# A change to a kernel

A Trainium2 kernel in raw Bass. Each change is traced through the code before it is run; then its result is given, and at the end why.

## The inputs

From the reference program:

~~~python
kernel_name = 'mk_prb_d1_jaxref_r4_1e84d6'
_drawn_inputs = setup_inputs
def setup_inputs(seed: int=0):
    np.random.seed(seed)
    _w = jnp.asarray
    def _L0_attn_setup():
        import jax, jax.numpy as jnp
        import numpy as np
        N_HEADS = 16
        HEAD_DIM = 64
        ROPE_THETA = 10000.0
        EPS = 1e-06
        def _rmsnorm(x, w):
            rms = jnp.sqrt(jnp.mean(jnp.square(x), axis=-1, keepdims=True) + EPS)
            return x / rms * w
        def _rope(x, cos, sin):
            x1, x2 = jnp.split(x, 2, axis=-1)
            return jnp.concatenate([x1 * cos - x2 * sin, x1 * sin + x2 * cos], axis=-1)
        key = jax.random.key(seed)
        ks = jax.random.split(key, 3)
        B, T, C = (2, 512, 256)
        x = jax.random.normal(ks[0], (B, T, C), dtype=jnp.float32)
        wqkv = jax.random.normal(ks[1], (3 * N_HEADS * HEAD_DIM, C), dtype=jnp.float32) * C ** (-0.5)
        wo = jax.random.normal(ks[2], (C, N_HEADS * HEAD_DIM), dtype=jnp.float32) * (N_HEADS * HEAD_DIM) ** (-0.5)
        q_norm_w = jnp.ones((HEAD_DIM,), dtype=jnp.float32)
        k_norm_w = jnp.ones((HEAD_DIM,), dtype=jnp.float32)
        return {'x': x, 'wqkv': wqkv, 'wo': wo, 'q_norm_w': q_norm_w, 'k_norm_w': k_norm_w}
    _L0_attn_in = _L0_attn_setup()
    def _L0_ffn_setup():
        import jax, jax.numpy as jnp
        import numpy as np
        B, S, H, E = (2, 2048, 256, 8)
        SCALE = 0.5
        key = jax.random.key(seed)
        k1, k2 = jax.random.split(key)
        x = jax.random.normal(k1, (B, S, H), dtype=jnp.float32)
        gate_w = jax.random.normal(k2, (E, H), dtype=jnp.float32) * 0.02
        coeff = SCALE * (1.0 + 0.05 * jnp.arange(E, dtype=jnp.float32))
        expert_w = coeff[:, None, None] * jnp.eye(H, dtype=jnp.float32)
        return {'x': x, 'gate_w': gate_w, 'expert_w': expert_w}
    _L0_ffn_in = _L0_ffn_setup()
    _d = {'L0_attn_x': _L0_attn_in['x'], 'L0_attn_wqkv': _L0_attn_in['wqkv'], 'L0_attn_wo': _L0_attn_in['wo'], 'L0_attn_q_norm_w': _L0_attn_in['q_norm_w'], 'L0_attn_k_norm_w': _L0_attn_in['k_norm_w'], 'L0_ffn_gate_w': _L0_ffn_in['gate_w'], 'L0_ffn_expert_w': _L0_ffn_in['expert_w']}
    _x0 = _d['L0_attn_x']
    _d['L0_attn_x'] = jax.random.normal(jax.random.fold_in(jax.random.key(seed), 1), (16, 512, 256), dtype=_x0.dtype)
    del _x0
    return _d
def setup_inputs(seed=0):
    import zlib
    import numpy as np
    out = dict(_drawn_inputs(seed))
    spreads = {'L0_attn_q_norm_w': (1.0, 0.6), 'L0_attn_k_norm_w': (1.0, 0.6)}
    factors = {}
    for name, (base, spread) in spreads.items():
        noise = np.random.default_rng([zlib.crc32(name.encode()), seed]).standard_normal(out[name].shape)
        drawn = base * np.exp(spread * noise) if base else spread * noise
        out[name] = jnp.asarray(drawn.astype(out[name].dtype))
    for name, factor in factors.items():
        out[name] = (out[name] * factor).astype(out[name].dtype)
    return out
~~~

## The kernel

This version passes the check below. Parts that the changes do not touch are left out, as marked.

~~~python
from contextlib import ExitStack
from functools import lru_cache
import numpy as np
import concourse.bass as bass
from concourse import mybir
from concourse.alu_op_type import AluOpType as ALU
ACT = mybir.ActivationFunctionType
AX = mybir.AxisListType
F32 = mybir.dt.float32
F32R = mybir.dt.float32r
BF16 = mybir.dt.bfloat16
U32 = mybir.dt.uint32
I32 = mybir.dt.int32
P = 128
HEADS = 16
D = 64
HEADS_OF_PAIR = 2
PAIRS = HEADS // HEADS_OF_PAIR
SCALE = D ** -0.5
RMS_EPS = 1e-6
LN_EPS = 1e-5
MASKED = -1e30
TERMS = ((0, 0), (0, 1), (1, 0))
ITEMS = (1, 3, 2, 0)
BANKS = 4
GROUP = 2
DEPTH = 3
LAST = (1, 1, 1, 2, 2, 2, 3, 3, 3, 4, 4, 4, 5, 5, 5)
STATS_PAIR = 3
NORM_PAIR = 4
XT_PAIR = 6
START_PAIR = 1
CHOOSE_PAIR = 7
# ... lines 34 to 39 left out
def block_program(nc, x, wqkv_t, wo_t, norm_w, rope_cos, rope_sin, expert_t, out):
    B, T, C = x.shape
    NT = T // P
    NC = C // P
    E = expert_t.shape[2]
    PW = 2 * D
    U = B * PAIRS
    G = B // GROUP
    GT = GROUP * NT
    NS = GT + E - 1
# ... lines 50 to 52 left out
    with ExitStack() as ctx:
        def sb(name, shape, dt=F32):
            return ctx.enter_context(nc.sbuf_tensor(name, shape, dt))
        def sem(name):
            return ctx.enter_context(nc.semaphore(name))
# ... lines 58 to 62 left out
        ident = sb("ident", [P, P])
# ... lines 64 to 72 left out
        before = sb("before", [P, E, E])
# ... lines 74 to 103 left out
        y_rows_s = sb("y_rows_s", [P, 2, C])
# ... lines 105 to 108 left out
        qk_rot = sb("qk_rot", [P, NT, 2 * PW])
# ... lines 110 to 121 left out
        w_dram = nc.dram_tensor("w_dram", [E, P, 2, NC, C], F32).ap()
        x_dram = [nc.dram_tensor(f"x_dram{n}", [NS * P, C], F32).ap() for n in range(2)]
        y_dram = [nc.dram_tensor(f"y_dram{n}", [NS * P, C], F32).ap() for n in range(2)]
        ps_s = [ctx.enter_context(nc.psum_tensor(f"ps_s{i}", [P, 2, 512], F32)) for i in range(2)]
        ps_g = [ctx.enter_context(nc.psum_tensor(f"ps_g{i}", [P, 512], F32)) for i in range(BANKS)]
# ... lines 127 to 135 left out
        s_w_free = sem("s_w_free")
# ... lines 137 to 151 left out
        s_qk_t = sem("s_qk_t")
        s_qk_hi = sem("s_qk_hi")
        s_qk_lo = sem("s_qk_lo")
# ... lines 155 to 186 left out
        s_ys = sem("s_ys")
# ... lines 188 to 196 left out
        def live(u):
            return 0 <= u < U
        def pair_of(u):
            return u % PAIRS
        def batch_of(u):
            return u // PAIRS
        def gate_cols(u):
            return E if pair_of(u) == 0 else 0
        def tile(t):
            return slice(t * P, (t + 1) * P)
        def width(k):
            return (ITEMS[k] + 1) * P
        def turns_x(u):
            return pair_of(u) == XT_PAIR and 0 <= batch_of(u) and batch_of(u) + 1 < B
        def ranks_in(u):
            return batch_of(u) // GROUP if live(u) and u % (GROUP * PAIRS) == PAIRS - 1 else None
        def slots_in(u):
            if u >= U - PAIRS:
                return ranks_in(u - 1)
            return ranks_in(u - 2)
        @lru_cache(None)
        def sorted_tiles(u):
            found = []
            for g in range(G):
                for s in range(NS):
                    if u == (U - 6 + LAST[s] if g == G - 1 else min(U - 6, g * GROUP * PAIRS + 13 + s)):
                        found.append(g * NS + s)
            return tuple(found)
        def tiles_now(u):
            return sorted_tiles(u) if u >= U - 6 else ()
        def tiles_before(u):
            return sorted_tiles(u - 1) if u - 1 < U - 6 else ()
        def back_in(u):
# ... lines 230 to 234 left out
        def added_in(u):
            for b in range(B):
                g, half = divmod(b, GROUP)
                last = U + 1 + half if g == G - 1 else min(U, g * GROUP * PAIRS + (31 if g < G - 2 else 29) + 3 * half)
                if u == last:
                    return b, (0, 1) if last >= U else (1,)
                if u == last - 1 and last < U:
                    return b, (0,)
            return None
        def projection(u):
            if not 3 <= u < U + 3:
                return None
            return divmod(u - 3, 2)
# ... lines 248 to 251 left out
        def pt_parts(k):
            return ((0, 2),) if narrow(k) else ((0, 1), (1, 2))
        def pt_count(u, k, part):
            return len(pt_parts(k)) * u + part + 1
        @lru_cache(None)
        def uses(u):
            found = []
            now = tiles_now(u)
            if live(u):
                found += ["s"]
            found += [f"ex{i}" for i in tiles_before(u)]
            if live(u - 1):
                found += ["pt3.0"]
            found += [f"xs{i}" for i in sorted_tiles(u)[0:2]]
            if turns_x(u):
                found += ["xt0", "xt1", "o", "qkv0"]
            else:
                found += ["o"] * live(u - 1) + ["qkv0"] * live(u + 2)
            found += [f"ex{i}" for i in now[0:1]] + [f"xs{i}" for i in now[2:3]]
            if live(u + 2):
                found += ["qkv1"]
            if live(u):
                found += ["pt1.0"]
            if projection(u):
                found += ["proj"]
            if ranks_in(u) is not None:
                found += ["rank"]
            found += [f"ex{i}" for i in now[1:3]]
            if live(u):
                found += ["pt0.0", "pt1.1"]
            if live(u + 1):
                found += ["kt", "qt"]
            if live(u + 2):
                found += ["qkv2", "qkv3"]
            if live(u):
                found += ["pt2.0", "pt2.1"]
            return tuple(found)
        @lru_cache(None)
        def uses_until(u):
            return NC if u < -1 else uses_until(u - 1) + len(uses(u - 1))
        def g_bank(u, use):
            return (uses_until(u) + uses(u).index(use)) % BANKS
        def qkv_bank(u, t):
            return g_bank(u - 2, f"qkv{t}")
        def qk_bank(u, n):
            return g_bank(u - 1, ("kt", "qt")[n])
        def pt_bank(u, k, part):
            return g_bank(u + 1 if k == 3 else u, f"pt{k}.{part}")
        def score_ps(u, k):
            if k == 0:
                return ps_g[g_bank(u, "s")][:, :].rearrange("p (h w) -> p h w", h=HEADS_OF_PAIR)
# ... lines 303 to 308 left out
        def scatters(u):
            for n in range(3):
                g = slots_in(u - 1 - n)
                if g is not None and g < G - 1:
                    return g, range(3 * n, min(3 * n + 3, GT))
            for n in range(3):
                g = slots_in(u - n)
                if g == G - 1:
                    return g, range(3 * n, min(3 * n + 3, GT))
            return None
        def gathers(u):
# ... lines 320 to 331 left out
        def loads(i, of=2):
            return 16 * (i // of + 1)
        STAGES = (0, 1, 2, 4, 6, PAIRS)
# ... lines 335 to 337 left out
        def weight_chunks():
            stop = [E * (p > 0) + p * 3 * PW for p in STAGES]
            one, two = stop[1], 3 * PW
            places = ((0, 0), (0, one), (0, 2 * one), (0, 2 * one + two), (1, 0), (1, 2 * two),
                      (2, 0), (3, 0), (4, 0), (2, 0))
            for n, (to, at) in enumerate(places):
                c, first, last = n % NC, stop[n // NC], stop[n // NC + 1]
                yield w_qkv[:, :, c, first:last], wqkv_t[:, c, first:last], staged[to][:, at:at + last - first]
# ... lines 346 to 417 left out
        def _(pool):
# ... lines 419 to 454 left out
            def row_deviations(b):
                pool.wait_ge(s_var_pool, b + 1)
                pool.tensor_tensor(ln_rstd[:, :], ln_ve[:, :], neg_half[:, 0, :], ALU.pow).then_inc(s_rstd_dve, 1)
# ... lines 458 to 490 left out
            def split_weights(n):
                pool.wait_ge(s_split_hi, n + 1)
                pool.tensor_tensor(w_out[:, 1, n, :], wo_raw[:, n, :], w_out[:, 0, n, :].bitcast(F32), ALU.subtract)\
                    .then_inc(s_wo_split, 1)
                pool.tensor_tensor(w_tile[:, n % 2, 1, :, :], we_raw[:, n % 2, :, :], w_tile[:, n % 2, 0, :, :].bitcast(F32),
                                   ALU.subtract).then_inc(s_we_split, 1)
            def find_tiles(g):
                def own(r):
                    r.then_inc(s_pool_self, 1)
                    pool.wait_ge(s_pool_self, seen(s_pool_self))
                pool.wait_ge(s_passed, g + 1)
                for n in (4, 2, 1):
                    own(pool.tensor_tensor(passed[:, :, 0:n], passed[:, :, 0:n], passed[:, :, n:2 * n], ALU.add))
                own(pool.tensor_scalar(tile_expert[:, :], passed[:, :, 0], float(E - 1), None, ALU.min))
                pool.tensor_copy(tile_expert_i[:, g % 2, :], tile_expert[:, :]).then_inc(s_tiles, 1)
            def start_rows(b, half):
# ... lines 507 to 511 left out
                if b == 1 and half == 0:
                    pool.wait_ge(s_w_free, 10)
                pool.tensor_tensor(acc[:, b % 4, rows, :], xin[:, rows, :], xn[:, b % GROUP, rows, :], ALU.add)\
                    .then_inc(s_x_free, 1)
            def unit(u):
# ... lines 517 to 523 left out
                    gather_rows(b, ts)
                if live(u):
                    pool.wait_ge(s_scaled_prob[1], u + 1)
                if live(u) and pair_of(u) == STATS_PAIR and batch_of(u) + 1 < B:
                    row_deviations(batch_of(u) + 1)
                if 0 <= u < E:
                    split_weights(u)
                if live(u) and pair_of(u) in (0, START_PAIR):
                    start_rows(batch_of(u), pair_of(u))
                found = ranks_in(u - 3) if u >= U - PAIRS else ranks_in(u - 2)
                if found is not None:
                    find_tiles(found)
                if live(u + 2):
                    if live(u + 1):
                        pool.wait_ge(s_qk_t, 2 * (u + 2))
                    rotate(u + 2, 0)
                    rotate(u + 2, 1)
# ... lines 541 to 555 left out
        def _(act):
            def take_xt(b):
                for c in range(NC):
                    act.wait_ge(s_xt, NC * b + c + 1)
                    act.activation(xn_t[:, 0, c, :], ps_g[xt_bank(b, c)][:, :], ACT.Copy).then_inc(s_xt_hi, 1)
            def take_qkv(u, t):
                gate = gate_cols(u)
                ps = ps_g[qkv_bank(u, t)][:, gate:]
                n = NT * u + t
                act.wait_ge(s_qkv, n + 1)
                if n >= 2:
                    act.wait_ge(s_sums, n - 1)
                act.activation(qk_sq[:, t % 2, :, 0:D], ps[:, 0:2 * PW].rearrange("p (n d) -> p n d", d=D), ACT.Square)
                if gate:
                    act.activation(scores_g[:, t, :], ps_g[qkv_bank(u, t)][:, 0:E], ACT.Copy).then_inc(s_gate, 1)
                if u >= 3:
                    act.wait_ge(s_o, u - 2)
                act.activation(v[:, u % 3, t, :], ps[:, 2 * PW:3 * PW], ACT.Copy).then_inc(s_v, 1)
            def take_qk(u, n):
                act.wait_ge(s_qk_t, 2 * u + n + 1)
                act.activation((k_t, q_t)[n][:, 0, :], ps_g[qk_bank(u, n)][:, :], ACT.Copy).then_inc(s_qk_hi, 1)
# ... lines 577 to 589 left out
            def take_pt(u, k, part):
                i, w = ITEMS[k], width(k)
                h0, h1 = pt_parts(k)[part]
                act.wait_ge(s_pt[k], pt_count(u, k, part))
                act.activation(prob_t[:, h0:h1, 0:i + 1, tile(i)],
                               ps_g[pt_bank(u, k, part)][:, 0:(h1 - h0) * w].rearrange("p (h j q) -> p h j q", h=h1 - h0, q=P),
                               ACT.Copy).then_inc(s_prob_t[k], 1)
            def scale_probs(u, k):
                w = width(k)
                act.wait_ge(s_inv[k // 2], u + 1)
                for h in range(HEADS_OF_PAIR):
                    r = act.activation(prob[:, h, prob_at(k):prob_at(k) + w], prob[:, h, prob_at(k):prob_at(k) + w], ACT.Copy,
                                       scale=sum_inv[:, k, h:h + 1])
                r.then_inc(s_scaled_prob[k], 1)
            def split_weights(n):
                act.wait_ge(s_wo_loaded, 16)
                act.activation(w_out[:, 0, n, :], wo_raw[:, n, :], ACT.Copy)
                act.wait_ge(s_we_loaded[n % 2], loads(n))
                if n >= 2:
                    act.wait_ge(s_we_stored[n % 2], loads(n - 2))
                act.activation(w_tile[:, n % 2, 0, :, :], we_raw[:, n % 2, :, :], ACT.Copy).then_inc(s_split_hi, 1)
            def take_o(u):
                act.wait_ge(s_o, u + 1)
                act.activation(o_t[:, 0, u % 4, :], ps_g[g_bank(u + 1, "o")][:, :], ACT.Copy).then_inc(s_o_hi, 1)
            def take_xs(u, i):
                act.wait_ge(s_xs_t, i + 1)
                act.activation(x_cols_s[:, i % DEPTH, 0, :, :].rearrange("p c t -> p (c t)"), ps_g[g_bank(u, f"xs{i}")][:, 0:C],
                               ACT.Copy).then_inc(s_xs_hi, 1)
            def take_ys(u, i):
                act.wait_ge(s_expert, i + 1)
                if i >= 2:
                    act.wait_ge(s_y_stored[i % 2], loads(i - 2))
                act.activation(y_rows_s[:, i % 2, :], ps_g[g_bank(u, f"ex{i}")][:, 0:C], ACT.Copy).then_inc(s_ys, 1)
            def unit(u):
                now = tiles_now(u)
                if live(u - 1):
                    take_pt(u - 1, 2, 1)
                    scale_probs(u - 1, 3)
                if 0 <= u < 4:
                    high_weights(6 + u)
                if 0 <= u < E:
                    split_weights(u)
                if live(u):
                    softmax(u, 0)
                for i in tiles_before(u):
                    take_ys(u, i)
                if live(u - 1):
                    take_pt(u - 1, 3, 0)
                if turns_x(u):
                    for i in sorted_tiles(u):
                        take_xs(u, i)
                    take_xt(batch_of(u) + 1)
                if live(u):
                    softmax(u, 1)
                for i in sorted_tiles(u)[0:2] if not turns_x(u) else ():
                    take_xs(u, i)
                if live(u):
                    softmax(u, 3)
                if live(u - 1):
                    take_o(u - 1)
                if live(u + 2):
                    take_qkv(u + 2, 0)
                for i in now[0:1]:
                    take_ys(u, i)
                for i in now[2:3]:
                    take_xs(u, i)
                if live(u):
                    scale_probs(u, 0)
                if live(u + 2):
                    take_qkv(u + 2, 1)
                if live(u):
                    if u == 0:
                        act.wait_ge(s_w_free, 4)
                    take_pt(u, 1, 0)
                    softmax(u, 2)
                for i in now[1:3]:
                    take_ys(u, i)
                if live(u):
                    take_pt(u, 0, 0)
                if live(u + 1):
                    take_qk(u + 1, 0)
                if live(u):
                    take_pt(u, 1, 1)
                if live(u + 1):
                    take_qk(u + 1, 1)
                if u == -1:
                    high_weights(4)
                    high_weights(5)
                if live(u + 2):
                    take_qkv(u + 2, 2)
                    take_qkv(u + 2, 3)
                if live(u):
                    take_pt(u, 2, 0)
            def high_weights(n):
                dst, src, raw = tuple(weight_chunks())[n]
                act.wait_ge(w_loaded[n], 16)
                act.activation(dst[:, 0, :], raw, ACT.Copy).then_inc(s_w_hi, 1)
# ... lines 687 to 694 left out
        def _(pe):
            until = [() for _ in range(BANKS)]
            def bank(i, *released):
                for sem, n in until[i]:
                    pe.wait_ge(sem, n)
                until[i] = released
                return ps_g[i]
            def product(ps, lhs, rhs, parts):
                for c in parts:
                    for a, b in TERMS:
# ... lines 705 to 707 left out
            def transpose_xn(b):
                pe.wait_ge(s_xn_pe, b + 1)
                for c in range(NC):
                    ps = bank(xt_bank(b, c), (s_xt_lo, NC * b + c + 1))
                    for t in range(NT):
                        r = pe.transpose(ps[:, tile(t)], xn[:, b % GROUP, t, tile(c)], ident[:, :])
                    r.then_inc(s_xt, 1)
            def qkv(u, t):
                b, gate = batch_of(u), gate_cols(u)
                at = E - gate + pair_of(u) * 3 * PW
                if pair_of(u) == 0 and t == 0:
                    pe.wait_ge(s_xt_lo, NC * (b + 1))
                if u in STAGES[1:-1] and t == 0:
                    pe.wait_ge(s_w_free, 2 * STAGES.index(u) + 2)
                n = NT * u + t
                product(bank(qkv_bank(u, t), (s_products, n + 1))[:, 0:gate + 3 * PW], lambda a, c: xn_t[:, a, c, tile(t)],
                        lambda w, c: w_qkv[:, w, c, at:at + gate + 3 * PW], range(NC)).then_inc(s_qkv, 1)
            def transpose_xs(u, i):
                pe.wait_ge(s_xs_loaded[i % DEPTH], loads(i, DEPTH))
                ps = bank(g_bank(u, f"xs{i}"), (s_xs_lo, i + 1))
                for c in range(NC):
                    r = pe.transpose(ps[:, tile(c)], x_rows_s[:, i % DEPTH, tile(c)], ident[:, :])
                r.then_inc(s_xs_t, 1)
            def expert(u, i):
                pe.wait_ge(s_xs_lo, i + 1)
                pe.wait_ge(s_w_tile[i % DEPTH], loads(i, DEPTH))
                product(bank(g_bank(u, f"ex{i}"), (s_ys, i + 1))[:, 0:C], lambda a, c: x_cols_s[:, i % DEPTH, a, c, :],
                        lambda w, c: w_tile[:, i % DEPTH, w, c, :], range(NC)).then_inc(s_expert, 1)
            def ranks(u):
                g, n = ranks_in(u), (GT + 1) * E
                pe.wait_ge(s_onehot, GROUP * (g + 1))
                ps = bank(g_bank(u, "rank"), (s_rank_taken, g + 1))
                pe.matmul(ps[:, 0:n], tri_b[:, :], onehot_b[:, :], start=True, stop=False, skip_group_check=True)
                for back in range(1, GT + 1):
                    r = pe.matmul(ps[:, back * E:n], ones_b[:, :], onehot_b[:, 0:n - back * E], start=False,
                                  stop=(back == GT), skip_group_check=True)
                r.then_inc(s_rank, 1)
            def project(u):
                group, half = projection(u)
                pe.wait_ge(s_o_lo, 2 * group + 2)
                pe.wait_ge(s_wo_split, pair_of(2 * group) + 2)
                ps = bank(g_bank(u, "proj"), (s_proj_added, u - 2))
                for t in (2 * half, 2 * half + 1):
                    r = product(ps[:, (t % 2) * C:(t % 2 + 1) * C], lambda a, n: o_t[:, a, (2 * group + n) % 4, tile(t)],
                                lambda w, n: w_out[:, w, pair_of(2 * group + n), :], range(2))
                r.then_inc(s_proj, 1)
            def transpose_qk(u):
                pe.wait_ge(s_scaled, u + 1)
                for n in range(2):
                    ps = bank(qk_bank(u, n), (s_qk_lo, 2 * u + n + 1))
                    for t in range(NT):
                        r = pe.transpose(ps[:, tile(t)], qk_rot[:, t, tile(1 - n)], ident[:, :])
                    r.then_inc(s_qk_t, 1)
            def scores(u):
                pe.wait_ge(s_qk_lo, 2 * (u + 1))
                if u >= 1:
                    for k in range(NT):
                        pe.wait_ge(s_prob[k], u)
                bank(g_bank(u, "s"), (s_prob[0], u + 1))
                def mask(h, k, half, first):
# ... lines 768 to 806 left out
            def transpose_probs(u, k, part):
                h0, h1 = pt_parts(k)[part]
                pe.wait_ge(s_scaled_prob[k], u + 1)
                ps = bank(pt_bank(u, k, part), (s_prob_t[k], pt_count(u, k, part)))
                for h in range(h0, h1):
                    for j in range(ITEMS[k] + 1):
                        r = pe.transpose(ps[:, tile((h - h0) * (ITEMS[k] + 1) + j)],
                                         prob[:, h, prob_at(k) + j * P:prob_at(k) + (j + 1) * P], ident[:, :])
                r.then_inc(s_pt[k], 1)
            def values(u):
                for k in range(NT):
                    pe.wait_ge(s_prob_t[k], pt_count(u, k, len(pt_parts(k)) - 1))
                ps = bank(g_bank(u + 1, "o"), (s_o_lo, u + 1))
                for j in range(NT):
                    for h in range(HEADS_OF_PAIR):
                        rows = slice(h * D, (h + 1) * D)
                        r = pe.matmul(ps[rows, j * P:], v[:, u % 3, j, rows], prob_t[:, h, j, j * P:],
                                      start=(j == 0), stop=(j == NT - 1), skip_group_check=True)
                r.then_inc(s_o, 1)
            def unit(u):
                now = tiles_now(u)
                if live(u):
                    scores(u)
                for i in tiles_before(u):
                    expert(u, i)
                if live(u - 1):
                    transpose_probs(u - 1, 3, 0)
                for i in sorted_tiles(u)[0:2]:
                    transpose_xs(u, i)
                if turns_x(u):
                    transpose_xn(batch_of(u) + 1)
                if live(u - 1):
                    values(u - 1)
                if live(u + 2):
                    qkv(u + 2, 0)
                for i in now[0:1]:
                    expert(u, i)
                for i in now[2:3]:
                    transpose_xs(u, i)
                if live(u + 2):
                    qkv(u + 2, 1)
                if live(u):
                    transpose_probs(u, 1, 0)
                if projection(u):
                    project(u)
                if ranks_in(u) is not None:
                    ranks(u)
                for i in now[1:3]:
                    expert(u, i)
                if live(u):
                    transpose_probs(u, 0, 0)
                    transpose_probs(u, 1, 1)
                if live(u + 1):
                    transpose_qk(u + 1)
                if live(u + 2):
                    qkv(u + 2, 2)
                    qkv(u + 2, 3)
                if live(u):
                    transpose_probs(u, 2, 0)
                    transpose_probs(u, 2, 1)
            pe.wait_ge(s_masks_pe, 1)
            transpose_xn(0)
            pe.wait_ge(s_w_free, 2)
            for u in units:
                unit(u)
        @block.vector
        def _(dve):
# ... lines 874 to 883 left out
            def row_means(b):
                for t in range(NT):
                    r = dve.bn_aggr(ln_mv[:, t, :], ln_stat[:, t, :])
                own(r)
                dve.tensor_scalar(ln_ve[:, :], ln_mv[:, :, 1], LN_EPS, None, ALU.add).then_inc(s_var_pool, 1)
            def normalise_x(b, ts):
                if ts.start == 0:
                    dve.wait_ge(s_rstd_dve, b + 1)
                    if b == 1:
                        dve.wait_ge(s_zeroed, 32)
                    if b >= GROUP:
                        dve.wait_ge(s_scattered[b % GROUP], 16 * NT * (b // GROUP))
                for t in ts:
                    r = dve.tensor_scalar(xn[:, b % GROUP, t, :], xin[:, t, :], ln_mv[:, t, 0:1], ln_rstd[:, t:t + 1],
                                          ALU.subtract, ALU.mult)
                if ts.stop == NT:
                    r.then_inc(s_xn_pe, 1)
            def take_xt(b):
                for c in range(NC):
                    dve.wait_ge(s_xt_hi, NC * b + c + 1)
                    dve.tensor_tensor(xn_t[:, 1, c, :], ps_g[xt_bank(b, c)][:, :],
                                      xn_t[:, 0, c, :].bitcast(F32), ALU.subtract).then_inc(s_xt_lo, 1)
# ... lines 906 to 918 left out
            def take_rank(u):
                g = ranks_in(u)
                dve.wait_ge(s_rank, g + 1)
                dve.tensor_copy(rank[:, :, :].rearrange("p t e -> p (t e)"), ps_g[g_bank(u, "rank")][:, 0:(GT + 1) * E])\
                    .then_inc(s_rank_taken, 1)
            def find_first(g):
                dve.wait_ge(s_rank_taken, g + 1)
                if g >= 1:
                    dve.wait_ge(s_tiles, g)
                own(dve.tensor_tensor(filled[:, :, :], rank[:, GT, :].unsqueeze(2).to_broadcast([P, E, GT]),
                                      thresholds[:, :].unsqueeze(1).to_broadcast([P, E, GT]), ALU.is_gt))
                own(dve.tensor_reduce(tiles_of_e[:, :], filled[:, :, :], AX.X, ALU.add))
                own(dve.tensor_tensor(earlier[:, :, :], before[:, :, :], tiles_of_e[:, :].unsqueeze(1).to_broadcast([P, E, E]),
                                      ALU.mult))
                own(dve.tensor_reduce(first_tile[:, :], earlier[:, :, :], AX.X, ALU.add))
            def find_slots(g):
                own(dve.scalar_tensor_tensor(slot_of_e[:, :, :], first_tile[:, :].unsqueeze(1).to_broadcast([P, GT, E]),
                                             float(P), rank[:, 0:GT, :], ALU.mult, ALU.add))
                own(dve.tensor_tensor(slot_of_e[:, :, :], slot_of_e[:, :, :], onehot[:, :, :], ALU.mult))
                own(dve.tensor_reduce(slot[:, :], slot_of_e[:, :, :], AX.X, ALU.add))
                dve.tensor_copy(slot_i[:, g % 2, :], slot[:, :]).then_inc(s_slots, 1)
            def find_passed(g):
                own(dve.tensor_tensor(end_tile[:, :], first_tile[:, :], tiles_of_e[:, :], ALU.add))
                dve.tensor_tensor(passed[:, :, :], tile_no[:, :].unsqueeze(2).to_broadcast([P, NS, E]),
                                  end_tile[:, :].unsqueeze(1).to_broadcast([P, NS, E]), ALU.is_ge).then_inc(s_passed, 1)
            def take_xs(u, i):
                dve.wait_ge(s_xs_hi, i + 1)
                dve.tensor_tensor(x_cols_s[:, i % DEPTH, 1, :, :].rearrange("p c t -> p (c t)"),
                                  ps_g[g_bank(u, f"xs{i}")][:, 0:C],
                                  x_cols_s[:, i % DEPTH, 0, :, :].rearrange("p c t -> p (c t)").bitcast(F32), ALU.subtract)\
                    .then_inc(s_xs_lo, 1)
# ... lines 950 to 955 left out
            def rope_products(u, t):
                n, gate = NT * u + t, gate_cols(u)
                dve.wait_ge(s_v, n + 1)
                if n >= 2:
                    dve.wait_ge(s_rot, n - 1)
                src = ps_g[qkv_bank(u, t)][:, gate:gate + 2 * PW].rearrange("p (n h d) -> p n h d", n=2, h=2)
                for dst, table in ((qk_cos, t_cos), (qk_sin, t_sin)):
                    r = dve.tensor_tensor(dst[:, t % 2, :].rearrange("p (n h d) -> p n h d", n=2, h=2), src,
                                          table[:, t, :, :].unsqueeze(2).to_broadcast([P, 2, 2, D]), ALU.mult)
                r.then_inc(s_products, 1)
                dve.tensor_reduce(ss[:, t, :], qk_sq[:, t % 2, :, :], AX.X, ALU.add).then_inc(s_sums, 1)
            def take_qk(u):
                for n, dst in enumerate((k_t, q_t)):
                    dve.wait_ge(s_qk_hi, 2 * u + n + 1)
                    dve.tensor_tensor(dst[:, 1, :], ps_g[qk_bank(u, n)][:, :], dst[:, 0, :].bitcast(F32), ALU.subtract)\
                        .then_inc(s_qk_lo, 1)
            def row_max(u, k):
                dve.wait_ge(s_scores[k], u + 1)
                if k >= 2:
                    dve.wait_ge(s_scores[5 - k], u + 1)
                dve.tensor_reduce(neg_max[:, ITEMS[k], :], score_ps(u, k), AX.X, ALU.max, negate=True).then_inc(s_max[k], 1)
            def scale_probs(u, n):
                for k in (2 * n, 2 * n + 1):
                    dve.wait_ge(s_prob[k], u + 1)
                dve.reciprocal(sum_inv[:, 2 * n:2 * n + 2, :], row_sum[:, u % 2, 2 * n:2 * n + 2, :]).then_inc(s_inv[n], 1)
                dve.wait_ge(s_inv[n], u + 1)
                for k in (2 * n, 2 * n + 1):
                    if not narrow(k):
                        w = width(k)
                        for h in range(HEADS_OF_PAIR):
                            r = dve.tensor_scalar(prob[:, h, prob_at(k):prob_at(k) + w], prob[:, h, prob_at(k):prob_at(k) + w],
                                                  sum_inv[:, k, h:h + 1], None, ALU.mult)
                        r.then_inc(s_scaled_prob[k], 1)
            def take_o(u):
                dve.wait_ge(s_o_hi, u + 1)
                dve.tensor_tensor(o_t[:, 1, u % 4, :], ps_g[g_bank(u + 1, "o")][:, :], o_t[:, 0, u % 4, :].bitcast(F32), ALU.subtract)\
                    .then_inc(s_o_lo, 1)
            def take_projection(u):
                group, half = projection(u)
                b, i = batch_of(2 * group), g_bank(u, "proj")
                rows = slice(2 * half, 2 * half + 2)
                dve.wait_ge(s_proj, u - 2)
                if pair_of(2 * group) == 0:
                    dve.wait_ge(s_x_free, 2 * b + half + 1)
                if u >= 5:
                    dve.wait_ge(s_proj_added, u - 4)
                dve.tensor_tensor(acc[:, b % 4, rows, :], ps_g[i][:, :].rearrange("p (t c) -> p t c", c=C),
                                  acc[:, b % 4, rows, :], ALU.add).then_inc(s_proj_added, 1)
            def unit(u):
# ... lines 1005 to 1007 left out
                if live(u):
                    row_max(u, 0)
                    row_max(u, 1)
                    row_max(u, 3)
                    row_max(u, 2)
                if turns_x(u):
                    for i in sorted_tiles(u):
                        take_xs(u, i)
                    take_xt(batch_of(u) + 1)
                if 0 <= u < 4:
                    low_weights(6 + u)
                if live(u) and batch_of(u) + 1 < B:
                    b = batch_of(u) + 1
# ... lines 1021 to 1026 left out
                        normalise_x(b, range(0, 2))
                    if pair_of(u) == NORM_PAIR + 1:
                        normalise_x(b, range(2, NT))
                    if pair_of(u) == CHOOSE_PAIR:
                        choose(b)
                if u == 1:
                    choose(0)
                if slots_in(u) == G - 1:
                    find_first(G - 1)
                    find_slots(G - 1)
                    find_passed(G - 1)
                elif slots_in(u) is not None and slots_in(u) < G - 1:
                    find_slots(slots_in(u))
                    find_passed(slots_in(u))
                if ranks_in(u - 1) is not None and ranks_in(u - 1) < G - 1:
                    find_first(ranks_in(u - 1))
                if live(u):
                    scale_probs(u, 0)
                for i in sorted_tiles(u)[0:2] if not turns_x(u) else ():
                    take_xs(u, i)
                if live(u - 1):
                    take_o(u - 1)
                if live(u + 2):
                    rope_products(u + 2, 0)
                for i in now[2:3]:
                    take_xs(u, i)
                if live(u + 2):
                    rope_products(u + 2, 1)
                if projection(u):
                    take_projection(u)
                if ranks_in(u) is not None:
                    take_rank(u)
                if added_in(u):
                    b, halves = added_in(u)
                    for half in halves:
                        add_experts(b, half)
                if live(u):
                    scale_probs(u, 1)
                if live(u + 1):
                    take_qk(u + 1)
                if u == -1:
                    low_weights(4)
                    low_weights(5)
                if live(u + 2):
                    rope_products(u + 2, 2)
            def low_weights(n):
                dst, src, raw = tuple(weight_chunks())[n]
                dve.wait_ge(s_w_hi, n + 1)
                dve.tensor_tensor(dst[:, 1, :], raw, dst[:, 0, :].bitcast(F32), ALU.subtract)\
                    .then_inc(s_w_free, 1)
            dve.wait_ge(s_x_first, 16)
            row_stats(0, range(NT))
# ... lines 1079 to 1097 left out
def kernel(**inputs):
# ... lines 1099 to 1101 left out
    B, T, C = x.shape
# ... lines 1103 to 1121 left out
    args = [nc.dram_tensor(k, a.shape, mybir.dt.from_np(a.dtype), kind="ExternalInput").ap() for k, a in arrays.items()]
    args.append(nc.dram_tensor("out", x.shape, F32, kind="ExternalOutput").ap())
# ... lines 1124 to 1127 left out
~~~

## The check

Each version is built for the chip and then run in the instruction-level simulator with its race detector on. The run must end, and the outputs must be finite and agree with the reference within bounds. A version can fail by a data race, a semaphore race, a deadlock, NaN or inf, wrong values, a read of memory that it has not written, or a refusal by the build. The simulator fills memory that was never written with NaN and refuses most reads of bytes that still belong to an earlier tile.

## Change 1, to the kernel above

~~~diff
--- before.py
+++ after.py
@@ -209,11 +209,13 @@
         def turns_x(u):
             return pair_of(u) == XT_PAIR and 0 <= batch_of(u) and batch_of(u) + 1 < B
         def ranks_in(u):
-            return batch_of(u) // GROUP if live(u) and u % (GROUP * PAIRS) == PAIRS - 1 else None
+            if u == U - PAIRS - 1:
+                return G - 1
+            return batch_of(u) // GROUP if live(u) and u % (GROUP * PAIRS) == PAIRS and u < U - PAIRS else None
+        def first_in(u):
+            return ranks_in(u)
         def slots_in(u):
-            if u >= U - PAIRS:
-                return ranks_in(u - 1)
-            return ranks_in(u - 2)
+            return G - 1 if u == U - PAIRS - 1 else ranks_in(u - 1) if u < U - PAIRS - 1 else None
         @lru_cache(None)
         def sorted_tiles(u):
             found = []
@@ -259,32 +261,44 @@
             now = tiles_now(u)
             if live(u):
                 found += ["s"]
-            found += [f"ex{i}" for i in tiles_before(u)]
             if live(u - 1):
-                found += ["pt3.0"]
-            found += [f"xs{i}" for i in sorted_tiles(u)[0:2]]
+                found += ["o"]
             if turns_x(u):
-                found += ["xt0", "xt1", "o", "qkv0"]
+                found += ["xt0", "xt1", "proj"] + [f"ex{i}" for i in tiles_before(u)] + ["qkv0", "qkv1", "pt1.0"]
             else:
-                found += ["o"] * live(u - 1) + ["qkv0"] * live(u + 2)
-            found += [f"ex{i}" for i in now[0:1]] + [f"xs{i}" for i in now[2:3]]
-            if live(u + 2):
-                found += ["qkv1"]
-            if live(u):
-                found += ["pt1.0"]
-            if projection(u):
-                found += ["proj"]
+                found += [f"xs{i}" for i in now[0:2]]
+                if live(u + 2):
+                    found += ["qkv0", "qkv1"]
+                if live(u):
+                    found += ["pt1.0"]
+                if projection(u):
+                    found += ["proj"]
             if ranks_in(u) is not None:
                 found += ["rank"]
+            if now:
+                found += [f"ex{i}" for i in tiles_before(u)]
+            found += [f"ex{i}" for i in now[0:1]] + [f"xs{i}" for i in now[2:3]]
+            if live(u):
+                found += ["pt0.0"]
+            if not turns_x(u) and not now:
+                found += [f"ex{i}" for i in tiles_before(u)]
+            if live(u + 1):
+                found += ["kt"]
+            if live(u):
+                found += ["pt1.1"]
+            if live(u + 1):
+                found += ["qt"]
             found += [f"ex{i}" for i in now[1:3]]
-            if live(u):
-                found += ["pt0.0", "pt1.1"]
-            if live(u + 1):
-                found += ["kt", "qt"]
             if live(u + 2):
-                found += ["qkv2", "qkv3"]
+                found += ["qkv2"]
             if live(u):
                 found += ["pt2.0", "pt2.1"]
+            if live(u + 2):
+                found += ["qkv3"]
+            if live(u):
+                found += ["pt3.0"]
+            if not now:
+                found += [f"xs{i}" for i in sorted_tiles(u)]
             return tuple(found)
         @lru_cache(None)
         def uses_until(u):
@@ -296,7 +310,7 @@
         def qk_bank(u, n):
             return g_bank(u - 1, ("kt", "qt")[n])
         def pt_bank(u, k, part):
-            return g_bank(u + 1 if k == 3 else u, f"pt{k}.{part}")
+            return g_bank(u, f"pt{k}.{part}")
         def score_ps(u, k):
             if k == 0:
                 return ps_g[g_bank(u, "s")][:, :].rearrange("p (h w) -> p h w", h=HEADS_OF_PAIR)
@@ -309,11 +323,7 @@
         def scatters(u):
             for n in range(3):
                 g = slots_in(u - 1 - n)
-                if g is not None and g < G - 1:
-                    return g, range(3 * n, min(3 * n + 3, GT))
-            for n in range(3):
-                g = slots_in(u - n)
-                if g == G - 1:
+                if g is not None:
                     return g, range(3 * n, min(3 * n + 3, GT))
             return None
         def gathers(u):
@@ -524,15 +534,14 @@
                     gather_rows(b, ts)
                 if live(u):
                     pool.wait_ge(s_scaled_prob[1], u + 1)
-                if live(u) and pair_of(u) == STATS_PAIR and batch_of(u) + 1 < B:
+                if live(u) and pair_of(u) == NORM_PAIR and batch_of(u) + 1 < B:
                     row_deviations(batch_of(u) + 1)
                 if 0 <= u < E:
                     split_weights(u)
                 if live(u) and pair_of(u) in (0, START_PAIR):
                     start_rows(batch_of(u), pair_of(u))
-                found = ranks_in(u - 3) if u >= U - PAIRS else ranks_in(u - 2)
-                if found is not None:
-                    find_tiles(found)
+                if ranks_in(u - 2) is not None:
+                    find_tiles(ranks_in(u - 2))
                 if live(u + 2):
                     if live(u + 1):
                         pool.wait_ge(s_qk_t, 2 * (u + 2))
@@ -623,63 +632,72 @@
             def unit(u):
                 now = tiles_now(u)
                 if live(u - 1):
-                    take_pt(u - 1, 2, 1)
-                    scale_probs(u - 1, 3)
+                    take_pt(u - 1, 3, 0)
+                if not tiles_now(u - 1):
+                    for i in sorted_tiles(u - 1):
+                        take_xs(u - 1, i)
                 if 0 <= u < 4:
                     high_weights(6 + u)
                 if 0 <= u < E:
                     split_weights(u)
                 if live(u):
                     softmax(u, 0)
-                for i in tiles_before(u):
-                    take_ys(u, i)
-                if live(u - 1):
-                    take_pt(u - 1, 3, 0)
-                if turns_x(u):
-                    for i in sorted_tiles(u):
-                        take_xs(u, i)
-                    take_xt(batch_of(u) + 1)
-                if live(u):
                     softmax(u, 1)
-                for i in sorted_tiles(u)[0:2] if not turns_x(u) else ():
-                    take_xs(u, i)
-                if live(u):
-                    softmax(u, 3)
                 if live(u - 1):
                     take_o(u - 1)
+                for i in now[0:2]:
+                    take_xs(u, i)
+                if turns_x(u):
+                    take_xt(batch_of(u) + 1)
+                if live(u):
+                    scale_probs(u, 0)
+                if turns_x(u):
+                    softmax(u, 3)
+                    softmax(u, 2)
+                    for i in tiles_before(u):
+                        take_ys(u, i)
                 if live(u + 2):
                     take_qkv(u + 2, 0)
+                    take_qkv(u + 2, 1)
+                if live(u) and not turns_x(u):
+                    softmax(u, 3)
+                if live(u):
+                    if u == 0:
+                        act.wait_ge(s_w_free, 4)
+                    take_pt(u, 1, 0)
+                if live(u) and not turns_x(u):
+                    softmax(u, 2)
+                if now:
+                    for i in tiles_before(u):
+                        take_ys(u, i)
                 for i in now[0:1]:
                     take_ys(u, i)
                 for i in now[2:3]:
                     take_xs(u, i)
                 if live(u):
-                    scale_probs(u, 0)
-                if live(u + 2):
-                    take_qkv(u + 2, 1)
-                if live(u):
-                    if u == 0:
-                        act.wait_ge(s_w_free, 4)
-                    take_pt(u, 1, 0)
-                    softmax(u, 2)
-                for i in now[1:3]:
-                    take_ys(u, i)
-                if live(u):
                     take_pt(u, 0, 0)
+                if not turns_x(u) and not now:
+                    for i in tiles_before(u):
+                        take_ys(u, i)
                 if live(u + 1):
                     take_qk(u + 1, 0)
                 if live(u):
                     take_pt(u, 1, 1)
                 if live(u + 1):
                     take_qk(u + 1, 1)
+                for i in now[1:3]:
+                    take_ys(u, i)
                 if u == -1:
                     high_weights(4)
                     high_weights(5)
                 if live(u + 2):
                     take_qkv(u + 2, 2)
+                if live(u):
+                    scale_probs(u, 3)
+                    take_pt(u, 2, 0)
+                    take_pt(u, 2, 1)
+                if live(u + 2):
                     take_qkv(u + 2, 3)
-                if live(u):
-                    take_pt(u, 2, 0)
             def high_weights(n):
                 dst, src, raw = tuple(weight_chunks())[n]
                 act.wait_ge(w_loaded[n], 16)
@@ -751,13 +769,12 @@
                     r = product(ps[:, (t % 2) * C:(t % 2 + 1) * C], lambda a, n: o_t[:, a, (2 * group + n) % 4, tile(t)],
                                 lambda w, n: w_out[:, w, pair_of(2 * group + n), :], range(2))
                 r.then_inc(s_proj, 1)
-            def transpose_qk(u):
+            def transpose_qk(u, n):
                 pe.wait_ge(s_scaled, u + 1)
-                for n in range(2):
-                    ps = bank(qk_bank(u, n), (s_qk_lo, 2 * u + n + 1))
-                    for t in range(NT):
-                        r = pe.transpose(ps[:, tile(t)], qk_rot[:, t, tile(1 - n)], ident[:, :])
-                    r.then_inc(s_qk_t, 1)
+                ps = bank(qk_bank(u, n), (s_qk_lo, 2 * u + n + 1))
+                for t in range(NT):
+                    r = pe.transpose(ps[:, tile(t)], qk_rot[:, t, tile(1 - n)], ident[:, :])
+                r.then_inc(s_qk_t, 1)
             def scores(u):
                 pe.wait_ge(s_qk_lo, 2 * (u + 1))
                 if u >= 1:
@@ -827,43 +844,56 @@
                 now = tiles_now(u)
                 if live(u):
                     scores(u)
-                for i in tiles_before(u):
-                    expert(u, i)
                 if live(u - 1):
-                    transpose_probs(u - 1, 3, 0)
-                for i in sorted_tiles(u)[0:2]:
-                    transpose_xs(u, i)
+                    values(u - 1)
                 if turns_x(u):
                     transpose_xn(batch_of(u) + 1)
-                if live(u - 1):
-                    values(u - 1)
+                    project(u)
+                    for i in tiles_before(u):
+                        expert(u, i)
+                for i in now[0:2]:
+                    transpose_xs(u, i)
                 if live(u + 2):
                     qkv(u + 2, 0)
+                    qkv(u + 2, 1)
+                if live(u):
+                    transpose_probs(u, 1, 0)
+                if projection(u) and not turns_x(u):
+                    project(u)
+                if ranks_in(u) is not None:
+                    ranks(u)
+                if now:
+                    for i in tiles_before(u):
+                        expert(u, i)
                 for i in now[0:1]:
                     expert(u, i)
                 for i in now[2:3]:
                     transpose_xs(u, i)
-                if live(u + 2):
-                    qkv(u + 2, 1)
-                if live(u):
-                    transpose_probs(u, 1, 0)
-                if projection(u):
-                    project(u)
-                if ranks_in(u) is not None:
-                    ranks(u)
+                if live(u):
+                    transpose_probs(u, 0, 0)
+                if not turns_x(u) and not now:
+                    for i in tiles_before(u):
+                        expert(u, i)
+                if live(u + 1):
+                    transpose_qk(u + 1, 0)
+                if live(u):
+                    transpose_probs(u, 1, 1)
+                if live(u + 1):
+                    transpose_qk(u + 1, 1)
                 for i in now[1:3]:
                     expert(u, i)
-                if live(u):
-                    transpose_probs(u, 0, 0)
-                    transpose_probs(u, 1, 1)
-                if live(u + 1):
-                    transpose_qk(u + 1)
                 if live(u + 2):
                     qkv(u + 2, 2)
-                    qkv(u + 2, 3)
                 if live(u):
                     transpose_probs(u, 2, 0)
                     transpose_probs(u, 2, 1)
+                if live(u + 2):
+                    qkv(u + 2, 3)
+                if live(u):
+                    transpose_probs(u, 3, 0)
+                if not now:
+                    for i in sorted_tiles(u):
+                        transpose_xs(u, i)
             pe.wait_ge(s_masks_pe, 1)
             transpose_xn(0)
             pe.wait_ge(s_w_free, 2)
@@ -1008,12 +1038,41 @@
                 if live(u):
                     row_max(u, 0)
                     row_max(u, 1)
+                if not tiles_now(u - 1):
+                    for i in sorted_tiles(u - 1):
+                        take_xs(u - 1, i)
+                if live(u):
                     row_max(u, 3)
                     row_max(u, 2)
+                if u == U - PAIRS - 1:
+                    choose(B - 1)
+                if live(u):
+                    scale_probs(u, 0)
+                if live(u - 1):
+                    take_o(u - 1)
+                for i in now[0:2]:
+                    take_xs(u, i)
                 if turns_x(u):
-                    for i in sorted_tiles(u):
-                        take_xs(u, i)
                     take_xt(batch_of(u) + 1)
+                    take_projection(u)
+                if live(u + 2):
+                    rope_products(u + 2, 0)
+                    rope_products(u + 2, 1)
+                if projection(u) and not turns_x(u):
+                    take_projection(u)
+                for i in now[2:3]:
+                    take_xs(u, i)
+                if ranks_in(u) is not None:
+                    take_rank(u)
+                if live(u):
+                    scale_probs(u, 1)
+                if live(u + 1):
+                    take_qk(u + 1)
+                if u == -1:
+                    low_weights(4)
+                    low_weights(5)
+                if live(u + 2):
+                    rope_products(u + 2, 2)
                 if 0 <= u < 4:
                     low_weights(6 + u)
                 if live(u) and batch_of(u) + 1 < B:
@@ -1027,48 +1086,19 @@
                         normalise_x(b, range(0, 2))
                     if pair_of(u) == NORM_PAIR + 1:
                         normalise_x(b, range(2, NT))
-                    if pair_of(u) == CHOOSE_PAIR:
+                    if pair_of(u) == CHOOSE_PAIR and b < B - 1:
                         choose(b)
                 if u == 1:
                     choose(0)
-                if slots_in(u) == G - 1:
-                    find_first(G - 1)
-                    find_slots(G - 1)
-                    find_passed(G - 1)
-                elif slots_in(u) is not None and slots_in(u) < G - 1:
+                if first_in(u) is not None:
+                    find_first(first_in(u))
+                if slots_in(u) is not None:
                     find_slots(slots_in(u))
                     find_passed(slots_in(u))
-                if ranks_in(u - 1) is not None and ranks_in(u - 1) < G - 1:
-                    find_first(ranks_in(u - 1))
-                if live(u):
-                    scale_probs(u, 0)
-                for i in sorted_tiles(u)[0:2] if not turns_x(u) else ():
-                    take_xs(u, i)
-                if live(u - 1):
-                    take_o(u - 1)
-                if live(u + 2):
-                    rope_products(u + 2, 0)
-                for i in now[2:3]:
-                    take_xs(u, i)
-                if live(u + 2):
-                    rope_products(u + 2, 1)
-                if projection(u):
-                    take_projection(u)
-                if ranks_in(u) is not None:
-                    take_rank(u)
                 if added_in(u):
                     b, halves = added_in(u)
                     for half in halves:
                         add_experts(b, half)
-                if live(u):
-                    scale_probs(u, 1)
-                if live(u + 1):
-                    take_qk(u + 1)
-                if u == -1:
-                    low_weights(4)
-                    low_weights(5)
-                if live(u + 2):
-                    rope_products(u + 2, 2)
             def low_weights(n):
                 dst, src, raw = tuple(weight_chunks())[n]
                 dve.wait_ge(s_w_hi, n + 1)
~~~

### Trace

1. The diff, in order.
 - `ranks_in`, `first_in`, `slots_in`: units for ranks, first tiles and slots.
 - `uses`: order of the four `ps_g` banks. `pt_bank`: `pt3.0` now belongs to unit u.
 - `scatters`: one rule. Pool: `row_deviations` moves from pair 3 to 4, and `find_tiles` to `ranks_in(u - 2)`.
 - Scalar `unit`: takes, softmaxes and scalings reordered.
 - PE: `transpose_qk(u, n)` split in two, and `unit` reordered.
 - Vector: `choose(B - 1)` early at one unit, `low_weights`, statistics, normalisation and `add_experts` late.

2. Sizes: B=16, PAIRS=8, U=128, G=8, NT=4, GT=8, NS=15. `ranks_in` gives units 8, 24, ..., 104 for g=0..6, and 119 for g=7; 120 is excluded by `u < U - PAIRS`. Slots come at 9, 25, ..., 105 and 119. Scatters come at 10, 11, 12, and for the last group at 120, 121, 122. These slot and scatter units equal the old ones, except that the last slots move from 120 to 119.

3. Are one-hots ready? `ranks(8)` waits `s_onehot` 2; `choose(1)` runs at vector unit 7. `ranks(119)` waits 16; `choose(15)` runs at 119 ahead of `scale_probs`. The gate columns of batch 15 were copied by `take_qkv(120, t)` in scalar unit 118. In 119 the vector order is `take_rank`, `find_first(7)`, `find_slots(7)`, `find_passed(7)`, which is the data order. `find_first(7)` waits `s_tiles` 7, met by pool unit 106. `find_tiles(7)` at pool 121 waits `s_passed` 8, from vector 119. The inside of `choose` is not printed.

4. Does PE take banks in the order of `uses`? Ordinary unit: s, o, qkv0, qkv1, pt1.0, proj, rank, pt0.0, ex, kt, pt1.1, qt, qkv2, pt2.0, pt2.1, qkv3, pt3.0, xs. PE `unit` runs the same list. Turning unit: s, o, xt0, xt1, proj, ex, qkv0, qkv1, pt1.0, again equal. `turns_x` starts at 6, so `projection(u)` is never None there. Unit 122 has two tiles (g=6, s=13 and 14), plus the one of 121 under `if now`; 123 to 127 have three each. Lists and calls match there too.

5. Can bank reuse lock? Each use needs the release four uses back. Plain unit: pt1.0 needs s (`s_prob[0]`), proj needs o (`s_o_lo`), pt0.0 needs qkv0 (`s_products`), kt needs qkv1, pt1.1 needs pt1.0, qt needs proj, qkv2 needs pt0.0, pt2.0 needs kt (`s_qk_lo`), pt2.1 needs pt1.1, qkv3 needs qt, pt3.0 needs qkv2. The scalar engine takes them in that order, and vector does `take_o`, ropes 0 and 1, projection, `scale_probs(u, 1)`, `take_qk`, rope 2. No release comes from work behind its own waiter.

6. First and last trips. Unit -2 starts at use 2: four qkv. Unit -1: qkv0, qkv1, kt, qt, qkv2, qkv3. There kt needs qkv2 of unit 0, and qt needs its qkv3, whose rope call lies in an unprinted vector line. That order in unit -1 is unchanged. Unit 127: s, o, xs, xs, pt1.0, proj, ex, xs, pt0.0, pt1.1, ex, ex, pt2.0, pt2.1, pt3.0; pt1.1 needs proj, the next ex needs the first ex (`s_ys`), the last ex needs the third xs. All are taken earlier by scalar or vector.

7. Turning unit 6: proj needs s, ex or qkv0 needs o. Scalar does softmaxes 0 and 1, `take_o`, `take_xt`; vector does `take_o`, `take_xt`, projection. `transpose_xn(1)` waits `s_xn_pe` 2, from the end of vector unit 5. `xn_t` is overwritten only after PE finished `qkv(7, 3)` in unit 5, as `s_xt` shows.

8. Are single buffers safe? `k_t`/`q_t` are rewritten in scalar `take_qk(u + 1, 0)` and `take_qk(u + 1, 1)`, after all four softmaxes of u, which follow the scores through `s_max`. `prob_t` is rewritten from `take_pt(u, 1, 0)`, after `take_o(u - 1)` waited `s_o`. `prob` for k=3 is taken at the start of unit u, before `softmax(u, 3)`. `v[(u+2) % 3]` waits `s_o` at least u, met by `values(u - 1)`. `sum_inv[2:4]` is rewritten after `s_prob[2]` and `s_prob[3]`, behind scalar's previous `scale_probs(u - 1, 3)`; the Trainium skill's ScalarE/VectorE queue description gives strict FIFO there. `o_t[(u-1) % 4]` follows the last project of unit u-5, at PE unit u-1 at the latest.

9. Moved vector work against pool. Pool in unit 4 does `row_deviations` after `s_scaled_prob[1]` 5, which vector raises before `normalise_x`. Had it stayed at pair 3, it could have waited on late statistics while rope 2 waits `s_rot` from the later `rotate`. The move removes that cycle, provided the unprinted `row_means` call is at pair 3 or earlier, as the passing pool order requires.

10. `low_weights(6 + u)` now comes late in units 0 to 3, after rope 2. `qkv(4, 0)` at PE unit 2 waits `s_w_free` 8, reached late in vector unit 1; `qkv(6, 0)` at unit 4 waits 10, reached late in unit 3. `start_rows(1, 0)` still waits 10. Scalar's wait for 4 still precedes the first `prob_t` write. What `staged` aliases is not printed.

11. `add_experts` now follows rope 2. Could pool `gather_rows` at the start of the same unit wait for it, with `rotate(u + 2, 0)` behind? Batches 0 and 1 add at units 30, 31 and 33, 34. The gather waits and `back_in` are unprinted, so the question stays open, without evidence of a cycle. For `acc`, b=0 ends in vector 31 and `start_rows(4, 0)` is pool 32.

12. Sorted tiles: outside the tail, xs i is transposed at the end of u and taken by scalar and vector in u+1 with `g_bank(u, ...)`, before `expert(u + 1, i)`. In 122 two new transposes precede the expert of 121's tile, so three `x_cols_s` slots are live, exactly DEPTH. The slot of tile i-3 is free because its expert ran in 121 at the latest. This asks that `fetch` of the second new tile precede the store of 121's tile on its queue; that order is not printed. It is the tightest spot.

13. `xn[0]` for b=2 is written at unit 12 after `s_scattered[0]` 64, raised by scatters of units 10 and 11. `slot_i[:, 1, :]` at 119 follows adds of batch 11 at 114. No new PSUM pairing: each bank's last reader is the releasing engine.

14. Weighing: printed bank orders, counts and buffers close. The riskiest new access is the reuse of `x_cols_s` and its fetches in unit 122, closed on chip by the PE order behind `act.wait_ge(s_xs_t, i + 1)`. What remains is a possible deadlock through unprinted fetch or gather order. The forecast is a pass.

Verdict before the run: it passes the check (chance of passing: 75 in 100).

### Result

The version passed the check.

## Why change 1 passed

A near version failed with a data race:

~~~text
RaceCondition: Single-core race (core 0)
READ(y_rows_s) without proper synchronization with prior op WRITE(y_rows_s) which is Activation instruction #3903, but this READ is only synchronized with Activation instructions through #3901. The current op is SDMA packets on HWDGE queue of SP (qSPDynamicHW) engines 0,1,2,3,4,5,6,7,8,9,10,11,12,13,14,15 (#372 on engine 0).
Prior Instruction I-14828 : ACT Activation wait:S[s_y_stored0]>=816 out=[dt.float32@y_rows_s_set:[[512, 128], [1, 256]]] in=[dt.float32@ps_g3_set:[[512, 128], [1, 256]], 0, 1, 0] func=ActivationFunctionType.Copy  update:S[s_ys]++1
[cut]
~~~

From that version to this one:

~~~diff
--- before.py
+++ after.py
@@ -276,8 +276,10 @@
             if ranks_in(u) is not None:
                 found += ["rank"]
+            if now:
+                found += [f"ex{i}" for i in tiles_before(u)]
             found += [f"ex{i}" for i in now[0:1]] + [f"xs{i}" for i in now[2:3]]
             if live(u):
                 found += ["pt0.0"]
-            if not turns_x(u):
+            if not turns_x(u) and not now:
                 found += [f"ex{i}" for i in tiles_before(u)]
             if live(u + 1):
@@ -666,4 +668,7 @@
                 if live(u) and not turns_x(u):
                     softmax(u, 2)
+                if now:
+                    for i in tiles_before(u):
+                        take_ys(u, i)
                 for i in now[0:1]:
                     take_ys(u, i)
@@ -672,5 +677,5 @@
                 if live(u):
                     take_pt(u, 0, 0)
-                if not turns_x(u):
+                if not turns_x(u) and not now:
                     for i in tiles_before(u):
                         take_ys(u, i)
@@ -858,4 +863,7 @@
                 if ranks_in(u) is not None:
                     ranks(u)
+                if now:
+                    for i in tiles_before(u):
+                        expert(u, i)
                 for i in now[0:1]:
                     expert(u, i)
@@ -864,5 +872,5 @@
                 if live(u):
                     transpose_probs(u, 0, 0)
-                if not turns_x(u):
+                if not turns_x(u) and not now:
                     for i in tiles_before(u):
                         expert(u, i)
~~~

The weak place is unit 122, the only unit with both kinds of expert work. `sorted_tiles(121)` is (102,), so `tiles_before(122)` gives 102, while `now` is (103, 104). Everything about y tiles is counted: `take_ys` waits `s_expert` for `i + 1` and increments `s_ys` by one, so the n-th increment must belong to tile n-1. That rule comes from the code.

In the near version scalar ran `take_ys` for 103, then `take_pt(u, 0, 0)`, then `take_ys` for 102. The copy of 103 was therefore the 103rd increment, the count that stands for tile 102. The message fits exactly. `s_y_stored0>=816` is `loads(100)` = 16·51, so the late write is `take_ys` of 102 into slot 0. It is Activation #3903, and the read was ordered only through #3901, two instructions earlier: tile 103's copy, with the `take_pt` copy between. The store's own wait is not printed; a count of 103 is likely.

The passing version puts `if now:` with `tiles_before(u)` ahead of `now[0:1]` in `uses`, on PE and on scalar. The order is 102, 103, 104 (the last in `now[1:3]`), and each count names its tile again. `and not now` stops tile 102 from running twice.

On a chip. No chip run of this version is shown, and a pass in the simulator leaves that open.

The trace in hindsight. The forecast was right. Step 4 came nearest: it placed "the one of 121 under `if now`" and matched the PE calls to `uses`, but compared orders only for banks. It never asked whether `s_ys` and `s_expert` increments still come in tile order, which is what the near version broke; step 14 named the `x_cols_s` reuse as riskiest instead. Its numbers there hold: tiles 102, 103, 104 use slots 0, 1, 2, and tile 101's expert ran in 121. Steps 3, 9, 10, 11 and 12 touched left-out lines (`choose`, the `row_means` call, `staged`, `gather_rows`, `fetch` and store order). The run settles the deadlock doubts of 11 and 12 for the simulator only.

To carry over. When work counted by one semaphore is issued from several loops of a unit, list the tile numbers at the boundary unit where the loops overlap, and check that the increments come in the order in which the waits count them.
